# A change to a kernel

A Trainium2 kernel in raw Bass. Each change is traced through the code before it is run; then its result is given, and at the end why.

## The inputs

From the reference program:

~~~python
kernel_name = 'mk_gnn_preln_d2_gnn_r8_a7d9f8'
~~~

The reference program's inputs, by name, type and shape:

~~~text
x: float32 [12500, 32]
src: int32 [400000]
dst: int32 [400000]
edge_attr_16: float32 [400000, 16]
edge_weight: float32 [400000]
L0_gnn_W_bond: float32 [16, 1024]
L0_gnn_b_bond: float32 [1024]
L0_gnn_W_ih: float32 [96, 32]
L0_gnn_W_hh: float32 [96, 32]
L0_gnn_b_ih: float32 [96]
L0_gnn_b_hh: float32 [96]
~~~

## The kernel

This version passes the check below. Parts that the changes do not touch are left out, as marked.

~~~python
from contextlib import ExitStack
import concourse.bass as bass
from concourse import mybir
F32 = mybir.dt.float32
BF16 = mybir.dt.bfloat16
I32 = mybir.dt.int32
ALU = mybir.AluOpType
ACT = mybir.ActivationFunctionType
AX = mybir.AxisListType
P = 128
STEPS = 4
CH = 4
# ... lines 13 to 15 left out
J1 = 25
# ... lines 17 to 28 left out
    def __init__(self, engine, sem, base=0):
        self.engine, self.sem, self.base, self.n = engine, sem, base, 0
# ... lines 31 to 34 left out
def pairs(engine, total, body):
    with engine.Fori(0, total // 2) as i:
        body(i * 2, 0, i)
        body(i * 2 + 1, 1, i)
    if total % 2:
        body(total - 1, 0, total // 2)
def pairs_after_first(engine, total, body):
    body(0, 0, 0, True)
    if total > 2:
        with engine.Fori(0, (total - 1) // 2) as i:
            body(i * 2 + 1, 1, i, False)
            body(i * 2 + 2, 0, i + 1, False)
    if total % 2 == 0:
        body(total - 1, 1, total // 2 - 1, False)
def gnn_program(nc, x, src, dst, attr, weight, w_bond, b_bond, w_ih, w_hh, b_ih, b_hh, out):
    N, D = x.shape
    E = src.shape[0]
    KA = attr.shape[1]
    assert D == 32 and KA == 16 and E % (P * J1) == 0
    HB = up(N, P) // P
# ... lines 55 to 57 left out
    IT1 = T1 // J1
# ... lines 59 to 67 left out
    NT = J3 * CPT
    NGR = IT3 // GI
    GW = GI * NT
    assert T3 * P < BIG and T2 * P < BIG and HB <= P and HB * D <= 7 * 512 and NT == P and T2 % 4 == 0
    r3 = nc.dram_tensor("edges_by_node", [T3 * P, W3], F32).ap()
    m2 = nc.dram_tensor("messages_by_bucket", [T2 * P, D + 1], F32).ap()
    st = nc.dram_tensor("chunk_sums", [NCH, D], F32).ap()
    ht = nc.dram_tensor("h_table", [HG * P, D], F32).ap()
# ... lines 76 to 81 stand in the diff
            return outer.enter_context(nc.semaphore(name))
        def alloc(stack):
            def sb(name, shape, dt=F32):
                return stack.enter_context(nc.sbuf_tensor(name, shape, dt))
            def pb(name, shape, dt=F32):
                return stack.enter_context(nc.psum_tensor(name, shape, dt))
            return sb, pb
        sb, _ = alloc(outer)
        iota_b = sb("iota_b", [P, P], BF16)
        iota1_b = sb("iota1_b", [P, P], BF16)
        iota1_f = sb("iota1_f", [P, P])
        part_f = sb("part_f", [P, 1])
        ident_f = sb("ident_f", [P, P])
        ident_b = sb("ident_b", [P, P], BF16)
        after_b = sb("after_b", [P, P], BF16)
        rest_b = sb("rest_b", [P, P], BF16)
        before_f = sb("before_f", [P, P])
        before_b = sb("before_b", [P, P], BF16)
        ones_f = sb("ones_f", [P, P])
        minus2 = sb("minus2", [P, 1])
        ones_b = sb("ones_b", [P, P], BF16)
# ... lines 103 to 113 left out
        def hold(engine):
            engine.sem_inc(s_seen, 1)
# ... lines 116 to 120 left out
        with ExitStack() as sort:
            sb, pb = alloc(sort)
            lo_s = sb("lo_s", [P, IT1 + 1, J1], BF16)
            hi_s = sb("hi_s", [P, IT1 + 1, J1], BF16)
            lo_d = sb("lo_d", [P, IT1 + 1, J1], BF16)
            hi_d = sb("hi_d", [P, IT1 + 1, J1], BF16)
            groups = [(a, a + JG) for a in range(0, J1, JG)]
            def onehots(eng, out, key, width):
                n = out.shape[1]
                return eng.tensor_tensor(out, iota_b[:, 0:width].unsqueeze(1).broadcast_to([P, n, width]),
                                         key.unsqueeze(2).broadcast_to([P, n, width]), ALU.is_equal)
# ... lines 132 to 137 stand in the diff
            s_zero = sem("zeros_made")
            s_fill = sem("tables_cleared")
            s_oh_v = sem("onehots_by_vector")
            s_oh_a = sem("onehots_by_scalar")
# ... lines 142 to 144 left out
            with ExitStack() as c1:
                sb, pb = alloc(c1)
                oh_s = [sb(f"oh_s{b}", [P, J1, P], BF16) for b in range(2)]
                oh_hs = [sb(f"oh_hs{b}", [P, J1, HB], BF16) for b in range(2)]
                oh_hd = [sb(f"oh_hd{b}", [P, J1, HB], BF16) for b in range(2)]
                oh_d = [sb(f"oh_d{b}", [P, J1, P], BF16) for b in range(2)]
                dist = sb("distance", [P, J1, P], BF16)
                key_v = [sb(f"key_v{b}", [P, 3, J1], BF16) for b in range(2)]
# ... lines 153 to 158 stand in the diff
                iota_i = sb("iota_i", [P, P], I32)
                part_i = sb("part_i", [P, 1], I32)
                pnode_s = pb("pnode_s", [P, P])
                pnode_d = pb("pnode_d", [P, P])
                block = c1.enter_context(nc.Block())
                @block.sync
                def _(sp):
# ... lines 166 to 171 stand in the diff
                        flat = table.rearrange("(p a) w -> p (a w)", p=P)
                        for at in range(0, flat.shape[1], 3200):
                            m = min(3200, flat.shape[1] - at)
                            sp.dma_start(flat[:, at:at + m], zeros[:, 0:m]).then_inc(s_fill, 16)
# ... lines 176 to 181 stand in the diff
                    pool.iota(part_i[:], [[1, 1]], base=0, channel_multiplier=1).then_inc(s_iota, 1)
                    pool.memset(zeros[:], 0.0).then_inc(s_iota, 1)
                    pool.memset(one_fill[:], 1.0).then_inc(s_iota, 1)
                    pool.wait_ge(s_iota, 4)
                    pool.sem_inc(s_zero, 1)
                @block.vector
                def _(dve):
# ... lines 189 to 191 left out
                    ch(dve.tensor_copy(iota_b[:], iota_i[:]))
                    ch(dve.tensor_copy(part_f[:], part_i[:]))
                    ch(dve.tensor_scalar(iota1_f[:], iota_f[:], 1.0, None, ALU.add))
                    ch(dve.tensor_scalar(ident_f[:], iota_f[:], part_f[:, 0:1], None, ALU.is_equal))
                    ch(dve.tensor_copy(ident_b[:], ident_f[:]))
                    ch(dve.tensor_scalar(before_f[:], iota_f[:], part_f[:, 0:1], None, ALU.is_gt))
                    ch(dve.tensor_copy(before_b[:], before_f[:]))
# ... lines 199 to 204 stand in the diff
                    dve.sem_inc(s_const, 1)
                    for keys in (lo_s, hi_s, lo_d, hi_d):
                        ch(dve.memset(keys[:, IT1], 0.0))
                    for n, (hi, lo) in enumerate(((hi_s, lo_s), (hi_d, lo_d))):
                        dve.wait_ge(s_keys, 16 * (n + 1))
                        ch(dve.tensor_scalar(tmp_i[:], key_i[:], 7, None, ALU.logical_shift_right))
# ... lines 211 to 216 stand in the diff
                        dve.wait_ge(s_cnt, it + 1)
                        st_ = Chain(dve, s_cv, it * 3 + base)
                        for k, key in enumerate((lo_s, hi_s, hi_d)):
                            st_(dve.tensor_copy(key_v[b][:, k, :], of(key, it)))
                        onehots(dve, oh_s[b][:], key_v[b][:, 0, :], P)
                        onehots(dve, oh_hs[b][:], key_v[b][:, 1, :], HB)
                        onehots(dve, oh_hd[b][:], key_v[b][:, 2, :], HB).then_inc(s_oh_v, 1)
                    pairs(dve, IT1, build)
                    ch.n += 3 * IT1
                    dve.wait_ge(s_cnt, IT1 + 2)
# ... lines 227 to 230 left out
                def _(act):
                    act.wait_ge(s_split, 2)
                    def build(it, b, i):
                        act.wait_ge(s_cnt, it + 1)
                        act.mul(neg[b][:], of(lo_d, it), -1.0).then_inc(s_neg, 1)
                        act.wait_ge(s_neg, it + 1)
                        act.wait_ge(s_oh_a, it)
                        for u in range(J1):
                            last = act.activation(dist[:, u, :], iota_b[:], ACT.Abs, bias=neg[b][:, u:u + 1], scale=1.0)
                        last.then_inc(s_dist, 1)
                        act.wait_ge(s_dist, it + 1)
                        act.activation(oh_d[b][:], dist[:], ACT.Relu, bias=ones_f[:, 0:1], scale=-1.0).then_inc(s_oh_a, 1)
                    pairs(act, IT1, build)
                @block.tensor
                def _(pe):
# ... lines 246 to 249 left out
                    def count(it, b, i):
                        pe.wait_ge(s_oh_v, it + 1)
                        pe.wait_ge(s_oh_a, it + 1)
                        for u in range(J1):
                            pe.matmul(pnode_s[:, 0:HB], oh_s[b][:, u, :], oh_hs[b][:, u, :], start=False, stop=False, skip_group_check=True)
                            last = pe.matmul(pnode_d[:, 0:HB], oh_d[b][:, u, :], oh_hd[b][:, u, :], start=False, stop=False, skip_group_check=True)
                        last.then_inc(s_cnt, 1)
# ... lines 257 to 263 left out
            with ExitStack() as c2:
                sb, pb = alloc(c2)
# ... lines 266 to 272 left out
                first = sb("first_chunk", [P, HB])
                colsum = sb("colsum", [P, HB])
                t1 = sb("plan_tmp", [P, HB])
                ps = pb("plan_psum", [P, 512])
# ... lines 277 to 284 left out
                def _(dve):
                    ch = Chain(dve, s_cv, steps_v[0])
                    one = ones_f[:, 0:1].broadcast_to([P, HB])
                    def product(*job):
                        jobs.append(job)
                        dve.sem_inc(s_pv, 1)
# ... lines 291 to 342 left out
                def _(pe):
                    for n, job in enumerate(jobs):
                        pe.wait_ge(s_pv, n + 1)
                        if job[0] == "transpose":
                            pe.transpose(job[1], job[2], ident_f[:]).then_inc(s_pp, 1)
# ... lines 348 to 392 stand in the diff
                place = [sb(f"place{b}", [P, J1], I32) for b in range(2)]
                slot = sb("slot", [P, J1])
# ... lines 395 to 493 stand in the diff
                        act.copy(row[b][:, :, W_WEIGHT], wt[b][:])
                        act.copy(row[b][:, :, W_DST].bitcast(I32), di[b][:])
                        act.add(row[b][:, :, W_LO_D], of(lo_d, it), 1.0).then_inc(s_row, 1)
                    pairs(act, IT1, body)
# ... lines 498 to 529 stand in the diff
                        for q in (2, 3):
                            ch(dve.scalar_tensor_tensor(out=quarter[:], in0=slot[:], scalar=float(q * QS), in1=quarter[:],
                                                        op0=ALU.is_ge, op1=ALU.add))
                        ch(dve.scalar_tensor_tensor(out=si[:], in0=quarter[:], scalar=-float(QS), in1=slot[:],
                                                    op0=ALU.mult, op1=ALU.add))
# ... lines 535 to 545 left out
                    def place_m2_a(ch, b):
                        ch(dve.tensor_copy(si[:], bpos[b][:]))
# ... lines 548 to 550 left out
                        ch(dve.tensor_scalar(pos, si[:], P - 1, L2, ALU.bitwise_and, ALU.logical_shift_left))
                        ch(dve.tensor_tensor(ti[:], ti[:], pos, ALU.bitwise_or))
                        ch(dve.tensor_scalar(si[:], si[:], 7 + L2, 7 + L2, ALU.logical_shift_right, ALU.logical_shift_left))
                        dve.tensor_tensor(pos, si[:], ti[:], ALU.bitwise_or).then_inc(s_place, 1)
# ... lines 555 to 592 stand in the diff
                    ch = Chain(dve, s_v3, last * KP + base)
                    for n in range(len(stages)):
                        place_stage(n, ch, last, last % 2, last // 2)
                @block.gpsimd
                def _(pool):
# ... lines 598 to 610 left out
                    pool.wait_ge(s_sc[0], 16 * J1 * ((IT1 + 1) // 2))
                    pool.wait_ge(s_sc[1], 16 * J1 * (IT1 // 2))
                    pool.wait_ge(s_flag, 16 * HB)
        lay = ExitStack()
        with lay:
# ... lines 616 to 631 left out
            def norm_relu(dve, ch, xin, xout, tmp):
# ... lines 633 to 638 left out
                dve.sem_inc(s_sq, 1)
# ... lines 640 to 646 left out
            with ExitStack() as c6:
                sb, pb = alloc(c6)
# ... lines 649 to 683 left out
                def _(dve):
                    ch = Chain(dve, s_cv, steps_v[0])
                    ch(dve.memset(xs[:, FULL:HG, :], 0.0)) if FULL < HG else None
                    dve.sem_inc(s_xz, 1)
                    ch(dve.memset(wx[:], 0.0))
                    dve.sem_inc(s_wz, 1)
# ... lines 690 to 697 left out
                    dve.sem_inc(s_xz, 1)
# ... lines 699 to 735 left out
            GPB = 2
            NB = J3 // GPB
            RING = 4
            KC = K1 * CPT
            with ExitStack() as c7:
                sb, pb = alloc(c7)
# ... lines 742 to 773 left out
                def _(sp):
                    def step(s):
                        def group(n0, ng, b, i, g, past):
                            for j in range(GI):
                                sp.wait_ge(s_a, n0 + j + 1)
                                sp.wait_ge(s_hb, n0 + j + 1)
                                sp.dma_start(rec[j][:], rows3[bass.ds(g * GI + j, 1)].rearrange("a p w -> (a p) w")).then_inc(s_rec[j], 16)
                            sp.wait_ge(s_scan, ng + 1)
                            sp.dma_start(fl[b][:], flag_rows[bass.ds(g, 1)].rearrange("a q c -> (a q) c")
                                         .unsqueeze(1).broadcast_to([NQ, QP, GW])).then_inc(s_fl[b], 16)
# ... lines 784 to 786 left out
                        for q in range(NQ - 1):
                            sp.dma_start(cr[:, q, :], st[QC * (q + 1) - 1:QC * (q + 1), :].broadcast_to([P, D])).then_inc(s_cr, 16)
# ... lines 789 to 796 left out
                def _(pool):
                    def step(s):
# ... lines 799 to 817 left out
                        for g in range(NG):
                            for h in range(g * GB, (g + 1) * GB):
                                pool.indirect_dma_start(
                                    out=sums[:, h, :], out_offset=None, in_=st,
                                    in_offset=bass.IndirectOffsetOnAxis(ap=last_chunk[:, h:h + 1], axis=0)).then_inc(s_g[g], 16)
                    nsteps(pool, step)
                @block.vector
                def _(dve):
# ... lines 826 to 833 left out
                    dve.sem_inc(s_a, GI)
                    dve.sem_inc(s_hb, GI)
                    dve.sem_inc(s_scan, 2)
                    def step(s):
                        def make_a(n, ng, j, b):
                            dve.wait_ge(s_rec[j], ng * 16 + 16)
                            dve.wait_ge(s_t, n * NB + NB)
                            dve.tensor_tensor(am[b][:], rec[j][:, :, 0:K1].unsqueeze(3).broadcast_to([P, J3, K1, CPT]),
                                              mask_ps.unsqueeze(1).unsqueeze(1).broadcast_to([P, J3, K1, CPT]),
                                              ALU.mult).then_inc(s_a, 1)
                        def scan(ng, b, uses):
# ... lines 845 to 848 left out
                            dve.tensor_tensor_scan(sc[b][:], fl[b][:], pm[:, 0:GW],
                                                   sc[1 - b][:, GW - 1:GW], ALU.mult, ALU.add).then_inc(s_scan, 1)
# ... lines 851 to 872 left out
                        def aggregate(g):
# ... lines 874 to 877 left out
                            for q in range(NQ - 1):
                                ch(dve.tensor_tensor(crt[:], cr[:, q, :].unsqueeze(1).broadcast_to([P, GB, D]),
                                                     spans[:, q, c].unsqueeze(2).broadcast_to([P, GB, D]), ALU.mult))
                                add = dve.tensor_tensor(agg, agg, crt[:], ALU.add)
                                if q < NQ - 2:
                                    ch(add)
                                else:
                                    add.then_inc(s_agg, 1)
                                    dve.wait_ge(s_agg, s * NG + g + 1)
                        def update(g):
# ... lines 888 to 891 left out
                            dve.tensor_tensor(tn[:], tn[:], pg[:, 0:GB, 2 * D:3 * D], ALU.add).then_inc(s_pre, 1)
# ... lines 893 to 895 left out
                            dve.tensor_tensor(h, tw[:], tn[:], ALU.add).then_inc(s_new, 1)
# ... lines 897 to 905 left out
                def _(pe):
                    pe.sem_inc(s_t, 2 * NB)
                    pe.sem_inc(s_msg, 2)
                    pe.sem_inc(s_tr, 2)
                    def step(s):
                        def weigh(ng, b, copied, part):
# ... lines 912 to 914 left out
                            for k in range(K1 * part // GI, K1 * (part + 1) // GI):
                                last = pe.matmul(pm[:, 0:GW], wb[:, k, :], ts[b][:, k, :], start=(k == 0), stop=(k == K1 - 1))
                            if part == GI - 1:
                                last.then_inc(s_msg, 1)
                        def turn_scan(ng, b):
# ... lines 920 to 922 left out
                            for t in range(GI):
                                last = pe.transpose(px[:, t, :], sc[b][:, t * NT:(t + 1) * NT], ident_f[:])
                            last.then_inc(s_tr, 1)
                        def group(n0, ng, b, i, g_, past):
                            for j in range(GI):
                                pe.wait_ge(s_a, n0 + (j + GI + 1))
                                pe.wait_ge(s_hb, n0 + (j + GI + 1))
                                for g in range(NB):
# ... lines 931 to 935 left out
                                    for u in range(g * GPB, (g + 1) * GPB):
                                        at = (u - g * GPB) * KC
                                        last = pe.matmul(pt[g % RING][:, at:at + KC], hq[j % 2][:, u, :, :].rearrange("p q d -> p (q d)"),
                                                         am[j % 2][:, u, :, :].rearrange("p k c -> p (k c)"), start=True, stop=True)
                                    last.then_inc(s_t, 1)
# ... lines 941 to 945 left out
                        for g in range(NG):
                            pe.wait_ge(s_agg, s * NG + g + 1)
                            pe.wait_ge(s_ct, s * NG + g)
                            for h in range(GB):
                                last = pe.transpose(pt[h // 4][0:2 * D + 2, (h % 4) * P:(h % 4 + 1) * P],
                                                    cat[:, g * GB + h, :], ident_f[:])
                            last.then_inc(s_catt, 1)
                            pe.wait_ge(s_ct, s * NG + g + 1)
                            pe.wait_ge(s_pre, s * NG + g)
                            for h in range(GB):
                                last = pe.matmul(pg[:, h, :], ct[:, h, :], wx[:], start=True, stop=True)
                            last.then_inc(s_gate, 1)
                    nsteps(pe, step)
                @block.scalar
                def _(act):
                    act.sem_inc(s_ts, RING)
                    act.sem_inc(s_sc, 1)
                    def step(s):
                        def store(ng, b, uses, g_):
                            act.wait_ge(s_tr, ng + 3)
                            act.wait_ge(s_st[b], uses * (16 * GI))
                            act.copy(sct[b][:], px[:]).then_inc(s_sc, 1)
# ... lines 968 to 971 left out
                        def spread_h(n, ng, j):
                            act.wait_ge(s_hg[j], ng * (16 * J3) + 16 * J3)
                            act.wait_ge(s_t, n * NB + NB)
                            for q in range(NQ):
                                k = slice(q * QP, (q + 1) * QP)
                                last = act.copy(hq[j % 2][k, :, q, :], hb[j][k, :, :])
                            last.then_inc(s_hb, 1)
                        def group(n0, ng, b, i, g_, past):
                            act.wait_ge(s_msg, ng + 1)
                            for j in range(GI):
                                spread_h(n0 + j, ng, j)
                                for g in range(NB):
# ... lines 984 to 987 left out
                                    at = j * NT + g * w
# ... lines 989 to 994 left out
                        for g in range(NG):
# ... lines 996 to 998 left out
                            act.copy(ct[:, 4:GB, :], pt[1][0:2 * D + 2, 0:(GB - 4) * P].rearrange("p (h l) -> p h l", l=P)).then_inc(s_ct, 1)
# ... lines 1000 to 1028 left out
            with ExitStack() as c8:
                sb, pb = alloc(c8)
# ... lines 1031 to 1059 left out
                def _(sp):
# ... lines 1061 to 1065 left out
                    def spread(g, b, i):
                        sp.wait_ge(s_gt, g + 1)
                        for j in range(GI):
                            sp.dma_start(gl[b][:, j, :].rearrange("c (q d) -> c q d", d=D),
                                         gx_rows[bass.ds(g * GI + j, 1)].rearrange("a c q d -> (a c) q d")).then_inc(s_gl[b], 16)
                        sp.wait_ge(s_gsc, g + 1)
                        sp.dma_start(fl[b][:], flag_rows[bass.ds(g, 1)].rearrange("a q c -> (a q) c")
                                     .unsqueeze(1).broadcast_to([NQ, QP, GW])).then_inc(s_fl2[b], 16)
                    def rows(g, b, i):
                        for j in range(GI):
                            sp.wait_ge(s_mm, (g * GI + j) * MP + MP)
                            sp.dma_start(rec[j][:], rows3[bass.ds(g * GI + j, 1)].rearrange("a p w -> (a p) w")).then_inc(s_rl[j], 16)
                            if j == 0:
                                sp.wait_ge(s_gst[b], i * (16 * GI) + 16 * GI)
                            sp.dma_start(ge[j][:].rearrange("p u d -> p (u d)"),
                                         gs_chunks[bass.ds(g * GI + j, 1)].rearrange("a k w -> (a k) w")
                                         .unsqueeze(1).broadcast_to([NQ * CPT, CH, J3 * D])).then_inc(s_ge[j], 16)
                    message_groups(sp, spread, rows)
                @block.vector
                def _(dve):
# ... lines 1086 to 1088 left out
                    dve.sem_inc(s_xz2, 1)
# ... lines 1090 to 1096 left out
                    dve.sem_inc(s_sq, 1)
# ... lines 1098 to 1103 left out
                    dve.sem_inc(s_g7, 1)
# ... lines 1105 to 1108 left out
                    dve.sem_inc(s_sv, 1)
# ... lines 1110 to 1112 left out
                    dve.sem_inc(s_mm, MP * GI)
                    dve.sem_inc(s_gsc, 2)
                    def spread(g, b, i):
# ... lines 1116 to 1119 left out
                        dve.tensor_tensor_scan(gsp[b][:], fl[b][:], pgt[:, 0:GW],
                                               gsp[1 - b][:, GW - 1:GW], ALU.mult, ALU.add).then_inc(s_gsc, 1)
# ... lines 1122 to 1156 left out
                def _(pe):
# ... lines 1158 to 1161 left out
                    def spread(g, b, i):
# ... lines 1163 to 1165 left out
                        for j in range(GI):
                            last = pe.transpose(pgt[:, j * NT:(j + 1) * NT], gl[b][:, j, :], ident_f[:])
# ... lines 1168 to 1171 left out
                        for j in range(GI):
                            last = pe.transpose(pgb[:, j, :], gpm[:, j, :], ident_f[:])
# ... lines 1174 to 1202 left out
            with ExitStack() as c9:
                sb, pb = alloc(c9)
# ... lines 1205 to 1227 left out
                def _(dve):
                    dve.memset(zero[:], 0.0).then_inc(s_z8, 1)
                    def build(it, b, i):
                        dve.wait_ge(s_ldn[b], i * 16 + 16)
                        dve.wait_ge(s_sum, it + 1)
                        for u in range(J2):
                            last = dve.tensor_scalar(on[b][:, u, :], iota1_f[:], mr[b][:, u, D:D + 1], None, ALU.is_equal)
                        last.then_inc(s_on, 1)
# ... lines 1236 to 1242 left out
                def _(pe):
# ... lines 1244 to 1247 left out
                    def body(it, b, i):
                        regs = [hi_registers(pe, pack_d, it * G + g) for g in range(G)]
                        pe.wait_ge(s_on, it + 1)
                        for u in range(J2):
                            last = pe.matmul(acc[:, bass.ds(regs[u // 4][u % 4] * D, D)], on[b][:, u, :], mr[b][:, u, 0:D],
                                             start=False, stop=False, skip_group_check=True)
                        last.then_inc(s_sum, 1)
# ... lines 1255 to 1273 left out
~~~

## The check

Each version is built for the chip and then run in the instruction-level simulator with its race detector on. The run must end, and the outputs must be finite and agree with the reference within bounds. A version can fail by a data race, a semaphore race, a deadlock, NaN or inf, wrong values, a read of memory that it has not written, or a refusal by the build. The simulator fills memory that was never written with NaN and refuses most reads of bytes that still belong to an earlier tile. The race detector takes semaphore waits and drains, with what follows from them, as order. Queue order serves between TensorE's matmuls and transposes, except in the row-tile case below; on another engine it does not order a compute instruction's write after an earlier compute instruction's read, whatever the distance. It also counts as data races, when nothing orders them, two engines on one PSUM bank and 32-partition quadrant, reads included; two matmuls from different row tiles of one tiling mode into one bank and quadrant; and two Pool instructions in which different Q7 cores both read or both write the same 16 partitions, the cores being counted from each operand's start partition. A wait on an engine's compute instruction covers its earlier compute instructions. Most reads of SBUF or PSUM bytes last written under another tensor's name are refused, padding included.

## Change 1, to the kernel above

~~~diff
--- before.py
+++ after.py
@@ -76,6 +76,8 @@
     gx = nc.dram_tensor("g_by_chunk", [NCH, D], F32).ap()
     gs = nc.dram_tensor("g_of_every_chunk", [NCH, D], F32).ap()
     flags = nc.dram_tensor("carry_flags", [NCH, 1], F32).ap()
+    keys_d = nc.dram_tensor("source_keys", [E], F32).ap()
+    lo_d_s = nc.dram_tensor("source_low_keys", [E], BF16).ap()
     outer = ExitStack()
     with outer:
         def sem(name):
@@ -132,6 +134,7 @@
             def of(keys, it):
                 return keys[:, bass.ds(it, 1), :].rearrange("p a u -> p (a u)")
             s_keys = sem("keys_loaded")
+            s_tab = sem("key_tables_stored")
             s_iota = sem("iotas_made")
             s_const = sem("constants_made")
             s_split = sem("keys_split")
@@ -153,6 +156,7 @@
                 neg = [sb(f"neg_lo_d{b}", [P, J1]) for b in range(2)]
                 key_i = sb("key_i", [P, IT1, J1], I32)
                 tmp_i = sb("tmp_i", [P, IT1, J1], I32)
+                key_fl = sb("key_as_float", [P, IT1, J1])
                 zeros = sb("zeros", [P, 3200])
                 one_fill = sb("one_fill", [P, NCH // P])
                 iota_f = sb("iota_f", [P, P])
@@ -166,6 +170,8 @@
                     sp.dma_start(key_i[:], src.rearrange("(i p u) -> p i u", p=P, u=J1)).then_inc(s_keys, 16)
                     sp.wait_ge(s_split, 1)
                     sp.dma_start(key_i[:], dst.rearrange("(i p u) -> p i u", p=P, u=J1)).then_inc(s_keys, 16)
+                    sp.dma_start(keys_d.rearrange("(i p u) -> p i u", p=P, u=J1), key_fl[:]).then_inc(s_tab, 16)
+                    sp.dma_start(lo_d_s.rearrange("(i p u) -> p i u", p=P, u=J1), lo_s[:, 0:IT1]).then_inc(s_tab, 16)
                     sp.wait_ge(s_zero, 1)
                     n = 0
                     for table in (r3, m2, gx):
@@ -176,6 +182,7 @@
                             n += 1
                     sp.dma_start(flags.rearrange("(p a) w -> p (a w)", p=P), one_fill[:]).then_inc(s_fill, 16)
                     sp.wait_ge(s_fill, 16 * (n + 1))
+                    sp.wait_ge(s_tab, 32)
                 @block.gpsimd
                 def _(pool):
                     pool.iota(iota_i[:], [[1, P]], base=0, channel_multiplier=0).then_inc(s_iota, 1)
@@ -199,6 +206,7 @@
                     ch(dve.tensor_scalar(after_b[:], iota_f[:], part_f[:, 0:1], None, ALU.is_lt))
                     ch(dve.tensor_scalar(rest_b[:], iota_f[:], part_f[:, 0:1], None, ALU.is_le))
                     ch(dve.memset(ones_f[:], 1.0))
+                    ch(dve.memset(ones_b[:], 1.0))
                     ch(dve.memset(minus2[:], -2.0))
                     ch(dve.memset(zrow[:], 0.0))
                     ch(dve.memset(oh_s[1][:, 0, :], 0.0))
@@ -211,6 +219,8 @@
                         ch(dve.tensor_copy(hi[:, 0:IT1], tmp_i[:]))
                         ch(dve.tensor_scalar(tmp_i[:], key_i[:], 127, None, ALU.bitwise_and))
                         ch(dve.tensor_copy(lo[:, 0:IT1], tmp_i[:]))
+                        if n == 0:
+                            ch(dve.tensor_copy(key_fl[:], key_i[:]))
                         dve.sem_inc(s_split, 1)
                     base = steps_v[0] + ch.n
                     def build(it, b, i):
@@ -348,45 +358,53 @@
                         else:
                             pe.matmul(job[0], job[1], job[2], start=True, stop=True).then_inc(s_pp, 1)
             s_ld = [sem(f"edges_loaded{b}") for b in range(2)]
+            s_kr = [sem(f"key_rows_loaded{b}") for b in range(2)]
+            s_lo = [sem(f"low_key_rows_loaded{b}") for b in range(2)]
             s_row = sem("rows_made")
             s_sc = [sem(f"rows_scattered{b}") for b in range(2)]
             s_v3 = sem("place_chain")
             s_flag = sem("flags_scattered")
             s_init = sem("starts_in_psum")
-            s_ob = sem("onehots_built")
+            s_cst = sem("constants_in_psum")
+            s_kv = sem("keys_copied")
+            s_oh = sem("src_onehots_built")
             s_obd = sem("dst_onehots_built")
-            s_nd = sem("dst_keys_negated")
-            s_dd = sem("dst_distances_made")
-            s_kv = sem("keys_copied")
-            s_tp = sem("onehots_transposed")
-            s_ev = sem("transposes_copied")
-            s_same = sem("src_row_in_psum")
+            s_abs = sem("distances_from_low_keys")
+            s_ot = sem("transposed_onehots_built")
+            s_bx = sem("earlier_of_bucket")
+            s_bxr = sem("earlier_of_bucket_read")
+            s_bp = sem("bucket_places_summed")
             s_nf = sem("next_free_copied")
+            s_add = sem("tiles_added")
             s_look = sem("slots_looked_up")
-            s_add = sem("tile_added")
-            s_bx = sem("earlier_of_bucket")
-            s_bxr = sem("bucket_place_read")
-            s_lr = sem("slot_read")
+            s_lr = sem("slots_read")
+            s_lk = sem("slots_summed")
             s_rp = sem("repetitions_counted")
             s_place = sem("places_made")
             with ExitStack() as c3:
                 sb, pb = alloc(c3)
+                S = 5
+                NS = J1 // S
+                BATCHES = ((0, 2), (2, S))
+                NB3 = len(BATCHES)
                 at_ = [sb(f"attr{b}", [P, J1, KA]) for b in range(2)]
                 wt = [sb(f"weight{b}", [P, J1]) for b in range(2)]
                 di = [sb(f"dst{b}", [P, J1], I32) for b in range(2)]
                 row = [sb(f"row{b}", [P, J1, W3]) for b in range(2)]
-                key_v = [sb(f"key3_{b}", [P, 2, J1], BF16) for b in range(2)]
-                key_f = [sb(f"key3_f{b}", [P, 3, J1]) for b in range(2)]
-                key_t = [sb(f"key_t{b}", [2 * J1, P], BF16) for b in range(2)]
-                row_of = sb("row_of", [2 * J1, J1, P], BF16)
-                negd = [sb(f"neg_hi_d{b}", [P, J1]) for b in range(2)]
-                distd = [sb(f"distance3_{b}", [P, HB], BF16) for b in range(2)]
+                key_v = [sb(f"key3_{b}", [P, 3, J1], BF16) for b in range(2)]
+                key_f = [sb(f"key3_f{b}", [P, J1]) for b in range(2)]
+                key_row = [sb(f"key_row{b}", [P, P * J1]) for b in range(2)]
+                lo_row = [sb(f"low_key_row{b}", [P, P * J1], BF16) for b in range(2)]
+                dist3 = [sb(f"distance3_{b}", [P, S, P], BF16) for b in range(2)]
+                ot_f = [sb(f"ot_f{b}", [P, J1, P]) for b in range(2)]
                 o_lo = [sb(f"o_lo{b}", [P, J1, P], BF16) for b in range(2)]
                 o_hi = [sb(f"o_hi{b}", [P, J1, HB], BF16) for b in range(2)]
-                o_bd = [sb(f"o_bd{b}", [P, J1, HB], BF16) for b in range(2)]
-                ot_f = [sb(f"ot_f{b}", [P, P]) for b in range(2)]
-                nfs = [sb(f"next_free{b}", [P, HB]) for b in range(2)]
-                junk = sb("junk", [P, HB])
+                o_bd = sb("o_bd", [P, 2 * J1 + S, HB], BF16)
+                neg_part = sb("neg_part", [P, 1])
+                nfs = [sb(f"next_free{k}", [P, HB]) for k in range(NB3)]
+                junk = [sb(f"junk{j}", [P, 3, P], BF16) for j in range(S)]
+                prod_b = sb("earlier_times_bucket", [P, S, HB])
+                prod_l = sb("slots_times_bucket", [P, S, HB])
                 rep_ = [sb(f"repetitions{b}", [P, J1]) for b in range(2)]
                 look = [sb(f"looked_up{b}", [P, J1]) for b in range(2)]
                 bpos = [sb(f"bucket_place{b}", [P, J1]) for b in range(2)]
@@ -395,99 +413,106 @@
                 quarter = sb("quarter", [P, J1])
                 si = sb("slot_i", [P, J1], I32)
                 ti = sb("slot_t", [P, J1], I32)
-                ptp = [pb(f"ptp{b}", [P, 8, P], BF16) for b in range(2)]
-                psame = [pb(f"psame{b}", [P, 512]) for b in range(2)]
-                plook = [pb(f"plook{b}", [P, 512]) for b in range(2)]
+                plook = [pb(f"plook{k}", [P, 512]) for k in range(2)]
+                pcon = pb("constants_psum", [P, 4, P])
                 nextf = pb("nextf", [P, 512])
                 nextb = pb("nextb", [P, 512])
                 block = c3.enter_context(nc.Block())
                 LS = QP.bit_length() - 1
                 L3 = J3.bit_length() - 1
                 L2 = J2.bit_length() - 1
-                def ring(b, u):
-                    return (b * J1 + u) % 2
+                EI = P * J1
+                SW = S * HB
+                def bank(ps):
+                    return ps[:, 0:SW].rearrange("p (j h) -> p j h", h=HB)
+                def dst_tiles(first, n):
+                    return o_bd[:, first:first + n, :].rearrange("p j h -> p (j h)")
                 @block.sync
                 def _(sp):
+                    def low_keys(it, b):
+                        sp.wait_ge(s_ot, it * NS + NS)
+                        hold(sp)
+                        sp.dma_start(lo_row[b][:], lo_d_s[bass.ds(it * EI, EI)].unsqueeze(0).broadcast_to([P, EI])).then_inc(s_lo[b], 16)
                     def load(it, b, i):
+                        low_keys(it, b)
+                        e = bass.ds(it * EI, EI)
+                        sp.wait_ge(s_rp, it * NS + NS)
+                        hold(sp)
+                        sp.dma_start(key_row[b][:], keys_d[e].unsqueeze(0).broadcast_to([P, EI])).then_inc(s_kr[b], 16)
                         sp.wait_ge(s_row, it + 1)
-                        e = bass.ds(it * (P * J1), P * J1)
+                        hold(sp)
                         sp.dma_start(at_[b][:], attr[e, :].rearrange("(p u) k -> p u k", p=P)).then_inc(s_ld[b], 16)
                         sp.dma_start(wt[b][:], weight[e].rearrange("(p u) -> p u", p=P)).then_inc(s_ld[b], 16)
                         sp.dma_start(di[b][:], dst[e].rearrange("(p u) -> p u", p=P)).then_inc(s_ld[b], 16)
                     pairs(sp, IT1, load)
+                    sp.wait_ge(s_ot, IT1 * NS + NS)
+                    sp.dma_start(lo_row[IT1 % 2][:], lo_d_s[0:EI].unsqueeze(0).broadcast_to([P, EI])).then_inc(s_lo[IT1 % 2], 16)
+                    sp.wait_ge(s_lo[IT1 % 2], 16 * (IT1 // 2 + 1))
                 @block.tensor
                 def _(pe):
                     pe.matmul(nextf[:, 0:HB], ident_f[:], slots[:], start=True, stop=False, skip_group_check=True)
-                    pe.matmul(nextb[:, 0:HB], ident_f[:], starts[:], start=True, stop=False, skip_group_check=True).then_inc(s_init, 1)
-                    def body(it, b, i):
-                        def turn(u):
-                            k = ring(b, u)
-                            if u <= 1:
-                                pe.wait_ge(s_ob, it * J1 + u + 1)
-                            if u == 0:
+                    pe.matmul(bank(nextb), ident_f[:], starts[:].unsqueeze(1).broadcast_to([P, S, HB]), start=True, stop=False,
+                              skip_group_check=True).then_inc(s_init, 1)
+                    def body(it, b, i, first):
+                        for s in range(NS):
+                            t = it * NS + s
+                            at = b * J1 + s * S
+                            if s == 0:
+                                pe.wait_ge(s_obd, it + 1)
+                            if first and s == 0:
+                                for r in range(1, S):
+                                    pe.matmul(nextb[:, r * HB:SW], ones_b[:], dst_tiles(0, S - r), start=False, stop=False, skip_group_check=True)
+                            else:
+                                pe.wait_ge(s_bxr, t)
+                                was = at - S if s or b else 2 * J1 - S
                                 hold(pe)
-                                pe.transpose(ptp[k][0:2 * J1, 1, :], key_v[b][:].rearrange("p a u -> p (a u)"), ident_b[:])
-                            pe.transpose(ptp[k][:, 0, :], o_lo[b][:, u, :], ident_b[:]).then_inc(s_tp, 1)
-                        def rest(u):
-                            pe.wait_ge(s_bxr, it * J1 + u + 1)
-                            pe.matmul(nextb[:, 0:HB], rest_b[:], o_bd[b][:, u, :], start=False, stop=False, skip_group_check=True)
-                        turn(0)
-                        for u in range(J1):
-                            t, k = it * J1 + u, ring(b, u)
-                            if u:
-                                rest(u - 1)
-                            if u == 0:
-                                pe.wait_ge(s_obd, t + 1)
-                            pe.matmul(nextb[:, 0:HB], before_b[:], o_bd[b][:, u, :], start=False, stop=False,
+                                pe.matmul(nextb[:, 0:SW], rest_b[:], dst_tiles(was, S), start=False, stop=False, skip_group_check=True)
+                                for r in range(1, S):
+                                    pe.matmul(nextb[:, 0:SW], ones_b[:], dst_tiles(was + r, S), start=False, stop=False, skip_group_check=True)
+                            pe.matmul(nextb[:, 0:SW], before_b[:], dst_tiles(at, S), start=False, stop=False,
                                       skip_group_check=True).then_inc(s_bx, 1)
-                            if u + 1 < J1:
-                                turn(u + 1)
-                            pe.wait_ge(s_ev, t + 3)
-                            pe.matmul(psame[k][:, 0:P], row_of[:, u, :], key_t[b][:], start=True, stop=True).then_inc(s_same, 1)
-                            pe.wait_ge(s_nf, t + 1)
-                            pe.matmul(nextf[:, 0:HB], o_lo[b][:, u, :], o_hi[b][:, u, :], start=False, stop=False,
-                                      skip_group_check=True).then_inc(s_add, 1)
-                            pe.matmul(plook[k][:, 0:HB], ot_f[k][:], nfs[k][:], start=True, stop=True).then_inc(s_look, 1)
-                        rest(J1 - 1)
-                    pe.sem_inc(s_look, 2)
-                    pairs(pe, IT1, body)
+                            if s == 0:
+                                pe.wait_ge(s_oh, it * 2 + 2)
+                            pe.wait_ge(s_ot, t + 1 + 2 * NS)
+                            for k, (j0, j1) in enumerate(BATCHES):
+                                pe.wait_ge(s_nf, t * NB3 + k + 1)
+                                hold(pe)
+                                for j in range(j0, j1):
+                                    last = pe.matmul(nextf[:, 0:HB], o_lo[b][:, s * S + j, :], o_hi[b][:, s * S + j, :], start=False, stop=False,
+                                                     skip_group_check=True)
+                                last.then_inc(s_add, 1)
+                                if k == 0:
+                                    pe.wait_ge(s_lr, t + 1)
+                                    hold(pe)
+                                for j in range(j0, j1):
+                                    last = pe.matmul(plook[(b + s) % 2][:, j * HB:(j + 1) * HB], ot_f[b][:, s * S + j, :], nfs[k][:],
+                                                     start=True, stop=True, skip_group_check=True)
+                            last.then_inc(s_look, 1)
+                    pairs_after_first(pe, IT1, body)
                 @block.scalar
                 def _(act):
                     act.sem_inc(s_row, 2)
-                    act.sem_inc(s_ev, 2)
+                    act.sem_inc(s_ot, 2 * NS)
+                    act.mul(neg_part[:], part_f[:], -1.0).then_inc(s_abs, 1)
                     act.wait_ge(s_init, 1)
-                    def negate(it, b):
-                        act.mul(negd[b][:], of(hi_d, it), -1.0).then_inc(s_nd, 1)
-                    def build_bd(it, b, u):
-                        t, k = it * J1 + u, ring(b, u)
-                        if u == 0:
-                            act.wait_ge(s_nd, it + 1)
-                        act.activation(distd[k][:], iota_b[:, 0:HB], ACT.Abs, bias=negd[b][:, u:u + 1], scale=1.0).then_inc(s_dd, 1)
-                        act.wait_ge(s_dd, t + 1)
-                        act.activation(o_bd[b][:, u, :], distd[k][:], ACT.Relu, bias=ones_f[:, 0:1], scale=-1.0).then_inc(s_obd, 1)
-                    negate(0, 0)
-                    build_bd(0, 0, 0)
-                    build_bd(0, 0, 1)
+                    def transposed(it, b, i, s):
+                        t = it * NS + s
+                        if s == 0:
+                            act.wait_ge(s_lo[b], i * 16 + 16)
+                        by_tile = lo_row[b][:].rearrange("l (p u) -> l u p", u=J1)
+                        act.wait_ge(s_abs, t + 1)
+                        act.activation(dist3[s % 2][:], by_tile[:, s * S:(s + 1) * S, :], ACT.Abs, bias=neg_part[:, 0:1], scale=1.0).then_inc(s_abs, 1)
+                        act.wait_ge(s_abs, t + 2)
+                        act.activation(ot_f[b][:, s * S:(s + 1) * S, :], dist3[s % 2][:], ACT.Relu, bias=ones_f[:, 0:1], scale=-1.0).then_inc(s_ot, 1)
+                    for s in range(NS):
+                        transposed(0, 0, 0, s)
                     def body(it, b, i):
-                        def copy(u):
-                            t, k = it * J1 + u, ring(b, u)
-                            act.wait_ge(s_tp, t + 1)
-                            if u == 0:
-                                act.copy(key_t[b][:], ptp[k][0:2 * J1, 1, :])
-                            act.copy(ot_f[k][:], ptp[k][:, 0, :]).then_inc(s_ev, 1)
-                        copy(0)
-                        for u in range(J1):
-                            t, k = it * J1 + u, ring(b, u)
-                            act.wait_ge(s_add, t)
-                            act.copy(nfs[k][:], nextf[:, 0:HB]).then_inc(s_nf, 1)
-                            if u + 1 < J1:
-                                copy(u + 1)
-                            if u == J1 - 3:
-                                negate(it + 1, 1 - b)
-                            if u + 2 < J1:
-                                build_bd(it, b, u + 2)
-                            else:
-                                build_bd(it + 1, 1 - b, u + 2 - J1)
+                        for s in range(NS):
+                            for k in range(NB3):
+                                c = (it * NS + s) * NB3 + k
+                                act.wait_ge(s_add, c)
+                                act.copy(nfs[k][:], nextf[:, 0:HB]).then_inc(s_nf, 1)
+                            transposed(it + 1, 1 - b, i + b, s)
                         act.wait_ge(s_ld[b], i * 48 + 48)
                         act.wait_ge(s_sc[b], i * (16 * J1))
                         act.copy(row[b][:, :, 0:KA], at_[b][:])
@@ -498,32 +523,35 @@
                 @block.vector
                 def _(dve):
                     KP = 18
-                    AHEAD = 3
                     c0 = Chain(dve, s_v3)
                     c0(dve.memset(row[0][:, :, W_ONE], 1.0))
                     c0(dve.memset(row[1][:, :, W_ONE], 1.0))
-                    for u in range(J1):
-                        c0(dve.tensor_scalar(row_of[:, u, :], part_f[0:2 * J1, 0:1].broadcast_to([2 * J1, P]), float(u), float(P),
-                                             ALU.is_equal, ALU.mult))
-                        c0(dve.scalar_tensor_tensor(out=row_of[:, u, :], in0=part_f[0:2 * J1, 0:1].broadcast_to([2 * J1, P]),
-                                                    scalar=float(u + J1), in1=row_of[:, u, :], op0=ALU.is_equal, op1=ALU.add))
+                    c0(dve.tensor_scalar(pcon[:, 0, :], iota1_f[:], -1.0, None, ALU.add))
+                    c0(dve.memset(pcon[:, 1:3, :], 1.0))
+                    c0(dve.tensor_copy(pcon[:, 3, :], after_b[:]))
                     base = c0.n
                     dve.sem_inc(s_lr, 2)
-                    dve.sem_inc(s_rp, 2)
+                    dve.sem_inc(s_rp, 2 * NS)
                     dve.sem_inc(s_place, 2)
                     dve.wait_ge(s_init, 1)
                     def take_keys(it, b):
-                        for n, key in enumerate((hi_s, lo_s)):
+                        for n, key in enumerate((lo_s, hi_s, hi_d)):
                             dve.tensor_copy(key_v[b][:, n, :], of(key, it)).then_inc(s_kv, 1)
-                        for n, key in enumerate((lo_s, hi_s)):
-                            dve.tensor_copy(key_f[b][:, n, :], of(key, it)).then_inc(s_kv, 1)
-                        dve.wait_ge(s_kv, it * 5 + 4)
-                        dve.scalar_tensor_tensor(out=key_f[b][:, 2, :], in0=key_f[b][:, 1, :], scalar=float(P), in1=key_f[b][:, 0, :],
+                        dve.wait_ge(s_kv, it * 4 + 3)
+                        dve.scalar_tensor_tensor(out=key_f[b][:], in0=key_v[b][:, 1, :], scalar=float(P), in1=key_v[b][:, 0, :],
                                                  op0=ALU.mult, op1=ALU.add).then_inc(s_kv, 1)
-                        dve.wait_ge(s_kv, it * 5 + 5)
-                    def build(it, b, u):
-                        dve.tensor_scalar(o_lo[b][:, u, :], iota_b[:], key_f[b][:, 0, u:u + 1], None, ALU.is_equal)
-                        dve.tensor_scalar(o_hi[b][:, u, 0:HB], iota_b[:, 0:HB], key_f[b][:, 1, u:u + 1], None, ALU.is_equal).then_inc(s_ob, 1)
+                    def equal(out, n, width, key):
+                        return dve.tensor_tensor(out, pcon[:, 0, 0:width].unsqueeze(1).broadcast_to([P, n, width]),
+                                                 key.unsqueeze(2).broadcast_to([P, n, width]), ALU.is_equal)
+                    def build_dst(it, b):
+                        if b == 0:
+                            equal(o_bd[:, 2 * J1:, :], S, HB, key_v[b][:, 2, 0:S])
+                        equal(o_bd[:, b * J1:(b + 1) * J1, :], J1, HB, key_v[b][:, 2, :]).then_inc(s_obd, 1)
+                    def build_lo(it, b):
+                        equal(o_lo[b][:], J1, P, key_v[b][:, 0, :]).then_inc(s_oh, 1)
+                    def build_hi(it, b):
+                        equal(o_hi[b][:], J1, HB, key_v[b][:, 1, :]).then_inc(s_oh, 1)
+                    builds = (take_keys, build_dst, build_lo, build_hi)
                     def place_r3_a(ch, b):
                         ch(dve.tensor_tensor(slot[:], look[b][:], rep_[b][:], ALU.add))
                         ch(dve.tensor_scalar(quarter[:], slot[:], float(QS), None, ALU.is_ge))
@@ -555,38 +583,53 @@
                     stages = (place_r3_a, place_r3_b, place_r3_c, place_m2_a, place_m2_b)
                     def place_stage(n, ch, it, b, i):
                         if n == 0:
-                            dve.wait_ge(s_lr, it * J1 + J1 + 2)
-                            dve.wait_ge(s_bxr, it * J1 + J1)
-                            dve.wait_ge(s_rp, it * J1 + J1 + 2)
+                            dve.wait_ge(s_lk, it * NS + NS)
+                            dve.wait_ge(s_bp, it * NS + NS)
+                            dve.wait_ge(s_rp, it * NS + 3 * NS)
                             dve.wait_ge(s_sc[b], i * (16 * J1))
                             dve.wait_ge(s_place, it + 2)
                         stages[n](ch, b)
                     take_keys(0, 0)
-                    for u in range(AHEAD):
-                        build(0, 0, u)
+                    dve.wait_ge(s_kv, 4)
+                    for n in (1, 2, 3):
+                        builds[n](0, 0)
                     def body(it, b, i, first):
                         ch = Chain(dve, s_v3, (it - 1) * KP + base) if not first else None
-                        for u in range(J1):
-                            t, k = it * J1 + u, ring(b, u)
+                        by_tile = key_row[b][:].rearrange("l (p u) -> l u p", u=J1)
+                        for s in range(NS):
+                            t = it * NS + s
+                            tiles = slice(s * S, (s + 1) * S)
                             dve.wait_ge(s_bx, t + 1)
-                            dve.tensor_tensor_reduce(out=junk[:], in0=nextb[:, 0:HB], in1=o_bd[b][:, u, :], scale=1.0, scalar=0.0,
-                                                     op0=ALU.mult, op1=ALU.add, accum_out=bpos[b][:, u:u + 1]).then_inc(s_bxr, 1)
-                            dve.wait_ge(s_same, t + 1)
-                            dve.scalar_tensor_tensor(out=psame[k][:, 0:P], in0=psame[k][:, 0:P], scalar=key_f[b][:, 2, u:u + 1],
-                                                     in1=after_b[:], op0=ALU.is_equal, op1=ALU.mult,
-                                                     accum_out=rep_[b][:, u:u + 1]).then_inc(s_rp, 1)
-                            if u == J1 - AHEAD - 1:
-                                take_keys(it + 1, 1 - b)
-                            if u + AHEAD < J1:
-                                build(it, b, u + AHEAD)
-                            else:
-                                build(it + 1, 1 - b, u + AHEAD - J1)
-                            dve.wait_ge(s_look, t + 3)
-                            dve.tensor_tensor_reduce(out=plook[k][:, 0:HB], in0=plook[k][:, 0:HB], in1=o_hi[b][:, u, :],
-                                                     scale=1.0, scalar=0.0, op0=ALU.mult, op1=ALU.add,
-                                                     accum_out=look[b][:, u:u + 1]).then_inc(s_lr, 1)
-                            if not first and u % 4 == 2 and u // 4 < len(stages):
-                                place_stage(u // 4, ch, it - 1, 1 - b, i + b - 1)
+                            if s == 0:
+                                dve.wait_ge(s_obd, it + 1)
+                            dve.wait_ge(s_bp, t)
+                            dve.tensor_tensor(prod_b[:], bank(nextb), o_bd[:, b * J1 + s * S:b * J1 + s * S + S, :], ALU.mult).then_inc(s_bxr, 1)
+                            if s == 0:
+                                dve.wait_ge(s_kr[b], i * 16 + 16)
+                                dve.wait_ge(s_kv, it * 4 + 4)
+                            dve.wait_ge(s_rp, t + 2 * NS)
+                            for j0, j1 in BATCHES:
+                                for j in range(j0, j1):
+                                    u, m = s * S + j, j - j0 + 1
+                                    last = dve.scalar_tensor_tensor(out=junk[j][:, 0:m, :], in0=by_tile[:, u - m + 1:u + 1, :], scalar=key_f[b][:, u:u + 1],
+                                                                    in1=pcon[:, 4 - m:4, :], op0=ALU.is_equal, op1=ALU.mult,
+                                                                    accum_out=rep_[b][:, u:u + 1])
+                            last.then_inc(s_rp, 1)
+                            dve.wait_ge(s_bxr, t + 1)
+                            dve.tensor_reduce(bpos[b][:, tiles], prod_b[:], AX.X, ALU.add).then_inc(s_bp, 1)
+                            if s == 1:
+                                dve.wait_ge(s_kv, it * 4 + 8)
+                            if s < len(builds):
+                                builds[s](it + 1, 1 - b)
+                            dve.wait_ge(s_look, t + 1)
+                            if s == 0:
+                                dve.wait_ge(s_oh, it * 2 + 2)
+                            dve.wait_ge(s_lk, t)
+                            dve.tensor_tensor(prod_l[:], bank(plook[(b + s) % 2]), o_hi[b][:, tiles, :], ALU.mult).then_inc(s_lr, 1)
+                            if not first:
+                                place_stage(s, ch, it - 1, 1 - b, i + b - 1)
+                            dve.wait_ge(s_lr, t + 3)
+                            dve.tensor_reduce(look[b][:, tiles], prod_l[:], AX.X, ALU.add).then_inc(s_lk, 1)
                         assert first or ch.n == KP, ch.n
                     pairs_after_first(dve, IT1, body)
                     last = IT1 - 1
~~~

### Trace

1. Hunks in order.
- H1: DRAM tables `keys_d` (f32), `lo_d_s` (bf16).
- H2: semaphore `s_tab`.
- H3: SBUF `key_fl`.
- H4: two stores on SP, from `key_fl` and `lo_s`, +16 each on `s_tab`.
- H5: SP waits `s_tab >= 32`.
- H6: memset of `ones_b`.
- H7: DVE copies `key_i` to `key_fl` when `n == 0`.
- H8: block c3 gets new semaphores, S=5, NS=5, NB3=2, and buffers `key_row`, `lo_row`, `ot_f`, `dist3`, a ring `o_bd`, `junk`, `prod_b`, `prod_l`.
- H9: PSUM is `plook[2]`, `pcon`, `nextf`, `nextb`; the SP, PE and ACT bodies are rewritten.
- H10: DVE fills `pcon`; new `take_keys` and `builds`.
- H11: new DVE body and `place_stage` waits.

2. H4, H5, H7. Is `key_fl` complete before its store? The copy goes through `ch` before `dve.sem_inc(s_split, 1)`, and SP waits `s_split >= 1` before both stores. The body of `Chain.__call__` is left out. `n == 1` rewrites neither `key_fl` nor `lo_s`. `s_tab` is waited only at its full 32, before the block ends, so c3 reads landed tables.

3. Space. New per-partition bytes: `key_row` 2×12800, `lo_row` 2×6400, `ot_f` 2×12800, `dist3` 2560, `junk` 3840, about 70 KiB, with `row_of` (6400) gone. The body of `up`, T1 and W3 are not printed, so no total is formed. PSUM takes five banks: `pcon` is 4×128×4 = 2048 bytes. `SW = 5*HB` must be at most 512; `HB = up(N, P) // P` is printed without the body of `up`, and the assert allows up to 112.

4. Operands. `equal`, the `scalar_tensor_tensor` and both products take one PSUM tensor input each, as the Trainium skill page "PSUM — Partial Sum Buffer" requires. DVE writes to `pcon` are f32. Only DVE touches `pcon`, and the `c0` chain precedes its reads. Matmul pairs match in dtype: `ones_b`/`o_bd` bf16, `ot_f`/`nfs` f32.

5. First reads. `dst_tiles(was + r, S)` for `it=1, s=0`: at=25, was=20, tiles 20..28, covered by `s_obd >= 2`. For `it=2, s=0`: was=45, tiles 45..53; tiles 50..54 are written by `build_dst` for `b == 0` just before the instruction carrying `s_obd`, and PE waits `s_obd >= 3`. The final builds read index IT1 of the key tiles, which the memsets fill.

6. SP against ACT on `s_ot`, which starts at 10. `low_keys(it)` waits `5it+5`. `lo_row[b]` was last read by `transposed(it-2)`, ending at 10+5(it-1) = 5it+5. The tail waits `5·IT1+5` and supplies `lo_row` for `transposed(IT1)`, with count 16(IT1//2+1) on both sides. `key_row` waits `s_rp >= 5it+5`, the end of iteration it-2 after the base of 10.

7. Can PE wait forever? `s_ot >= t+11` is met by `transposed(it, s)`, issued a body earlier. `s_nf` and `s_add` alternate: ACT copy c waits `s_add >= c`, PE batch c waits `s_nf >= c+1`. That also keeps the two engines off `nextf` together. `s_lr >= t+1` with base 2 means product t-2 has left the `plook` bank. Parity (b+s)%2 alternates across the boundary: it=0, s=4 gives 0; it=1, s=0 gives 1. SP `load(0)` needs only pre-increments, and `low_keys(1)` needs 10, also present. No cycle appears.

8. Is `nfs[k]` overwritten while PE reads it? Copy (t,0) waits `s_add >= 2t`, the add of (t-1, k=1). PE issued the lookups (t-1, k=0) before that add, so they are covered. Copy (t,1) waits the add (t,0), which follows lookups (t-1, k=1). Closed by `act.wait_ge(s_add, c)`.

9. `ot_f[b]` rewritten by `transposed(it+1, 1-b, s)` in body `it`. Its readers are the lookups of (it-1, s). The worst case is s=4, long covered. For s=0, ACT has waited `s_add >= 10it+1`, after those lookups. Ordered.

10. `dist3[s % 2]` on ACT. Abs writes it, Relu reads it. `s_abs` counts the `neg_part` mul as 1 and Abs(t) as t+2. The wait `s_abs >= t+2` orders Relu(t) after Abs(t). The wait `s_abs >= t+1` before Abs(t) covers Abs(t-1) and what came before it, so Relu(t-2) but not Relu(t-1). Inside one iteration s alternates, so Relu(t-2) is the previous reader, and the write is ordered.

11. Does the parity survive the iteration boundary? NS is odd and the index is `s % 2`, not `t % 2`. The prologue ends with `transposed(0,0,0,4)`: t=4, Relu(4) reads `dist3[0]` and increments `s_ot` to 15. The next call is `transposed(1,1,0,0)` in body 0: t=5, Abs(5) writes `dist3[0]` again.

12. Does any wait before Abs(5) cover Relu(4)? ACT's `s_add` waits in between:
- `s_add >= 0`: empty.
- `s_add >= 1`: PE's add (t=0, k=0). Before it PE waited `s_obd >= 1`, `s_oh >= 2`, `s_ot >= 11` (Relu(0) only) and `s_nf >= 1`.
- `s_nf >= 1` is the ACT copy into `nfs[0]` at c=0, issued after Relu(4). A wait on an engine's compute instruction covers its earlier compute instructions, so PE's add follows Relu(4), and ACT waits for that add before the second copy and Abs(5).
The suspicion of step 11 closes through `pe.wait_ge(s_nf, ...)` and `act.wait_ge(s_add, c)`. The same chain holds at every later boundary, up to t = 5·IT1.

13. DVE write-after-read. `prod_b` waits `s_bp >= t`, `prod_l` waits `s_lk >= t`, `junk` waits `s_rp >= t+10`. `take_keys(it+1)` at s=0 rewrites `key_v[1-b]`, read by builds of iteration it-2's body, and `key_f[1-b]`, read in it-1; `s_rp >= t+10` covers both. `build_dst(it+1)` at s=1 rewrites half 1-b, last read by PE at (it, s=0), covered by `s_bx >= t+1`. `o_lo`/`o_hi[1-b]` builds at s=2,3 follow `s_look` waits past iteration it-1.

14. `rep_[b]`, `bpos[b]`, `look[b]` rewritten at (it, s) against `place_stage` reads for it-2 in body it-1. `rep_` and `look` are read in stage 0. `bpos` is read in `place_m2_a` at s=3 through `ch`; the rewrite comes in the next body after `s_bxr` waits on later DVE instructions. `nextb` alternates by `s_bx` and `s_bxr >= t`.

15. Values. Within a batch, `rep_` counts equal keys in earlier tiles (ones in `pcon[1:3]`) and, in the own tile, columns below the partition (`after_b`); m ≤ 3 fits `junk`. Column j of `nextb` advances by rest(was+j), ones for was+j+1..was+j+4, and before(at+j), which is exactly five tiles. The first case seeds column c with tiles 0..c-1. `ot_f` is relu(1-|lo-l|), exact in bf16 up to 127.

16. Weighing. No printed line gives a certain fault. The riskiest access is Abs writing `dist3[0]` twice running at the boundary, closed through `s_nf` and `s_add`. Possible but unproven: SBUF space, `SW` above 512, and semaphore ordering. The forecast is a pass.

Verdict before the run: it passes the check (chance of passing: 62 in 100).

### Result

The version passed the check. It also gave the right result on a Trainium2 chip.

## Why change 1 passed

A near version failed with a data race:

~~~text
RaceCondition: Single-core race (core 0)
WRITE(junk) without proper synchronization with prior op WRITE(junk) which is DVE instruction #843, but this WRITE is only synchronized with DVE instructions through #839.
[cut]
~~~

From that version to this one (the hunks that bear on the fault; 2 others are left out):

~~~diff
--- before.py
+++ after.py
@@ -403,5 +403,5 @@
                 neg_part = sb("neg_part", [P, 1])
                 nfs = [sb(f"next_free{k}", [P, HB]) for k in range(NB3)]
-                junk = sb("junk", [P, 3, P], BF16)
+                junk = [sb(f"junk{j}", [P, 3, P], BF16) for j in range(S)]
                 prod_b = sb("earlier_times_bucket", [P, S, HB])
                 prod_l = sb("slots_times_bucket", [P, S, HB])
@@ -604,12 +603,14 @@
                             if s == 0:
                                 dve.wait_ge(s_obd, it + 1)
+                            dve.wait_ge(s_bp, t)
                             dve.tensor_tensor(prod_b[:], bank(nextb), o_bd[:, b * J1 + s * S:b * J1 + s * S + S, :], ALU.mult).then_inc(s_bxr, 1)
                             if s == 0:
                                 dve.wait_ge(s_kr[b], i * 16 + 16)
                                 dve.wait_ge(s_kv, it * 4 + 4)
+                            dve.wait_ge(s_rp, t + 2 * NS)
                             for j0, j1 in BATCHES:
                                 for j in range(j0, j1):
                                     u, m = s * S + j, j - j0 + 1
-                                    last = dve.scalar_tensor_tensor(out=junk[:, 0:m, :], in0=by_tile[:, u - m + 1:u + 1, :], scalar=key_f[b][:, u:u + 1],
+                                    last = dve.scalar_tensor_tensor(out=junk[j][:, 0:m, :], in0=by_tile[:, u - m + 1:u + 1, :], scalar=key_f[b][:, u:u + 1],
                                                                     in1=pcon[:, 4 - m:4, :], op0=ALU.is_equal, op1=ALU.mult,
                                                                     accum_out=rep_[b][:, u:u + 1])
~~~

The weakest place is the throw-away output of the counting `scalar_tensor_tensor` instructions on DVE. The message and the check supply the rule: two DVE writes to the same bytes need a wait or an explicit drain between them, and queue order does not count. The Trainium skill page "VectorE: DVE Perf Modes" warns of same-engine read-after-write.

Each group issues five such instructions with no wait between them, with m = 1, 2, 1, 2, 3. In the near version all five wrote `junk[:, 0:m, :]`, so all overlapped in row 0. The message reports `WRITE(junk)` against DVE instruction #843 while order reached only #839. The pair is likely two neighbours in one group; the message does not name them.

Of the next two lines, the first closes this. `out=junk[j][:, 0:m, :]` gives each instruction of a group its own tile. `dve.wait_ge(s_rp, t + 2 * NS)` also orders the reuse across groups, which `dve.wait_ge(s_lr, t + 3)` already covered: `s_rp` starts at 10 and group t raises it to t+11, so the wait for t+10 covers group t-1.

`dve.wait_ge(s_bp, t)` orders the rewrite of `prod_b` after the previous `tensor_reduce` has read it; a version lacking only that line was not run. No printed line reads `junk`, so the race would likely not alter results on a chip (not run).

The trace in hindsight. Recounted, step 9 has false details: `transposed(it+1, 1-b, s)` writes `ot_f[1-b]`, not `ot_f[b]`, and s=4 is no worst case, since for every s the wait `s_add >= 2t+1` lies five groups after the readers. Its conclusion that the rewrite is ordered holds. Step 13 came nearest the demonstrated risk: it quoted the `s_rp >= t+10` wait for `junk` across groups. It never tested the five unwaited writes inside one group, which the per-`j` tiles separate. Steps 10 to 12 closed a real suspicion on `dist3[0]` correctly, and step 16 ranked that riskiest, while the near version failed on `junk`. Steps 2 and 14 rested on the left-out body of `Chain`, and step 3 on the unprinted body of `up`, T1 and W3. The pass settles those doubts for these inputs: SBUF fits, `SW` fits one bank, and no semaphore race was found.

To carry over. When a change batches several DVE instructions with `accum_out` and no wait or explicit drain between them, check the discarded main output too: within a batch each instruction needs its own bytes, and reuse in the next batch needs a wait covering the previous writer or an explicit drain.
